# A change to a kernel

A Trainium2 kernel in raw Bass. Each change is traced through the code before it is run; then its result is given, and at the end why.

## The inputs

The reference program's inputs, by name, type and shape:

~~~text
x: float32 [8, 256, 256]
ctx_1024: float32 [8, 256, 256]
mask_BxS2_bk0: bool [8, 256]
L0_xattn_sa_wq: float32 [256, 1024]
L0_xattn_sa_wk: float32 [256, 1024]
L0_xattn_sa_wv: float32 [256, 1024]
L0_xattn_sa_wo: float32 [1024, 256]
L0_xattn_sa_bo: float32 [256]
L0_xattn_ca_wq: float32 [256, 1024]
L0_xattn_ca_wk: float32 [256, 1024]
L0_xattn_ca_wv: float32 [256, 1024]
L0_xattn_ca_wo: float32 [1024, 256]
L0_xattn_ca_bo: float32 [256]
L0_xattn_ln1_g: float32 [256]
L0_xattn_ln1_b: float32 [256]
L0_xattn_ln2_g: float32 [256]
L0_xattn_ln2_b: float32 [256]
L0_xattn_ln3_g: float32 [256]
L0_xattn_ln3_b: float32 [256]
L0_xattn_fc1_w: float32 [256, 1024]
L0_xattn_fc1_b: float32 [1024]
L0_xattn_fc2_w: float32 [1024, 256]
L0_xattn_fc2_b: float32 [256]
L0_ffn_w1s: float32 [256, 1024]
L0_ffn_w2s: float32 [256, 1024]
L0_ffn_w3s: float32 [1024, 256]
L0_ffn_W1: float32 [8, 256, 1024]
L0_ffn_W2: float32 [8, 256, 1024]
L0_ffn_W3: float32 [8, 1024, 256]
L0_ffn_Wg: float32 [256, 8]
~~~

## The kernel

This version passes the check below. Parts that the changes do not touch are left out, as marked.

~~~python
from contextlib import ExitStack
import concourse.bass as bass
from concourse import mybir
F32 = mybir.dt.float32
F32R = mybir.dt.float32r
BF16 = mybir.dt.bfloat16
I32 = mybir.dt.int32
U8 = mybir.dt.uint8
ACT = mybir.ActivationFunctionType
ALU = mybir.AluOpType
AX = mybir.AxisListType
P = 128
B, S, D = 8, 256, 256
T = B * S
H, DH = 16, 64
INNER = H * DH
FF = 1024
E = 8
KC = D // P
ST = S // P
PAIRS = H // 2
GROUPS = 4
HG = H // GROUPS
FC = FF // P
EPS = 1e-5
SCALE = DH ** -0.5
MASKED = -(2.0 ** 126)
LOWEST = -3.0e38
SLOT = 256
SLOTS = T // SLOT + E - 1
TT = T // P
class Links:
    def __init__(self, eng, sem, per_turn=0, turn=0, before=0):
        self.eng, self.sem, self.per_turn, self.turn, self.before, self.n = eng, sem, per_turn, turn, before, 0
    def mark(self, ins):
        ins.then_inc(self.sem, 1)
        self.n += 1
    def join(self):
        self.eng.wait_ge(self.sem, self.turn * self.per_turn + (self.before + self.n))
    def __call__(self, ins):
        self.mark(ins)
        self.join()
    def close(self):
        assert self.n == self.per_turn, (self.n, self.per_turn)
def product(pe, out, stationary, moving, start, stop):
    (wh, wl), (mh, ml) = stationary, moving
    pe.matmul(out, wl, mh, start=start, stop=False, skip_group_check=True)
    pe.matmul(out, wh, ml, start=False, stop=False, skip_group_check=True)
    return pe.matmul(out, wh, mh, start=False, stop=stop, skip_group_check=True)
def make_identity(pool, ident, sem):
    pool.memset(ident, 0.0).then_inc(sem, 1)
    pool.wait_ge(sem, 1)
    pool.affine_select(out=ident, in_=ident, compare_op=ALU.not_equal, fill=1.0, base=0,
                       pattern=[[-1, P]], channel_multiplier=1).then_inc(sem, 1)
def layer_norm(dve, link, gate, x, out, work, squares, stat, veps_ready, rstd_ready, rstd_at, g=None, beta=None):
    n = x.shape[1]
    total, nmean, ssq, veps, rstd = (stat[:, k, 0:n] for k in range(5))
    link(dve.tensor_reduce(total, x, AX.X, ALU.add))
    link(dve.tensor_scalar(nmean, total, -1.0 / D, None, ALU.mult))
    for t in range(n):
        link.mark(dve.tensor_scalar(work[:, t, :], x[:, t, :], nmean[:, t:t + 1], None, ALU.add))
    for t in range(n):
        link.join()
        dve.sem_inc(gate, 1)
        link.mark(dve.tensor_tensor_reduce(squares[:, t, :], work[:, t, :], work[:, t, :], 1.0, 0.0,
                                           ALU.mult, ALU.add, ssq[:, t:t + 1]))
    link.join()
    dve.tensor_scalar(veps, ssq, 1.0 / D, EPS, ALU.mult, ALU.add).then_inc(veps_ready, 1)
    dve.wait_ge(rstd_ready, rstd_at)
    for t in range(n):
        if g is None:
            link.mark(dve.tensor_scalar(out[:, t, :], work[:, t, :], rstd[:, t:t + 1], None, ALU.mult))
        else:
            link.mark(dve.scalar_tensor_tensor(out=out[:, t, :], in0=work[:, t, :],
                                               scalar=rstd[:, t:t + 1], in1=g, op0=ALU.mult, op1=ALU.mult))
# ... lines 76 to 80 left out
def norm_links(n, affine):
    return 2 + 3 * n + (n if affine else 0)
def load_weights(nc, weights, prefix):
    PIECE = 2048
    with ExitStack() as ctx:
# ... lines 86 to 90 left out
        for w, (hi, lo) in weights:
            k, n = w.shape
            step = PIECE // n
            for c in range(0, k // P, step):
                pieces.append((w.rearrange("(c p) n -> p c n", p=P)[:, c:c + step, :], n,
                               hi[:, c * n:(c + step) * n], lo[:, c * n:(c + step) * n]))
        with nc.Block() as block:
            @block.sync
            def _(sp):
                for i, (src, n, _, _) in enumerate(pieces):
                    if i >= 3:
                        sp.wait_ge(lo_ready, i - 2)
                    sp.dma_start(raw[i % 3][:, :].rearrange("p (c n) -> p c n", n=n), src).then_inc(landed[i % 3], 16)
            @block.scalar
            def _(act):
                for i, (_, _, hi, _) in enumerate(pieces):
                    act.wait_ge(landed[i % 3], 16 * (i // 3 + 1))
                    act.activation(hi, raw[i % 3][:, :], ACT.Copy).then_inc(hi_ready, 1)
            @block.vector
            def _(dve):
                for i, (_, _, hi, lo) in enumerate(pieces):
                    dve.wait_ge(hi_ready, i + 1)
                    dve.tensor_tensor(lo, raw[i % 3][:, :], hi.bitcast(F32), ALU.subtract).then_inc(lo_ready, 1)
def attention(nc, name, cross, x_rows, ctx_rows, mask, wq, wk, wv, wo, bo, g, beta, out_rows):
    with ExitStack() as ctx:
        def sb(n, shape, dt=F32):
            return ctx.enter_context(nc.sbuf_tensor(f"{name}_{n}", shape, dt))
        def psum(n):
            return ctx.enter_context(nc.psum_tensor(f"{name}_{n}", [P, 512], F32))
        def sem(n):
            return ctx.enter_context(nc.semaphore(f"{name}_{n}"))
        def split(n, shape):
            return sb(n + "_hi", shape, F32R), sb(n + "_lo", shape, F32R)
        WQ, WK, WV, WO = (split(n, [P, KC * INNER]) for n in ("wq", "wk", "wv", "wo"))
        load_weights(nc, list(zip((wq, wk, wv, wo), (WQ, WK, WV, WO))), name)
        def wpart(W, c, a, b):
            return tuple(w[:, c * INNER + a:c * INNER + b] for w in W)
        NSRC = 2 if cross else 1
        xin = [sb(f"xin{i}", [P, ST, D]) for i in range(NSRC)]
        qrow = sb("qrow", [P, ST, D]) if not cross else xin[0]
        resid = sb("resid", [P, ST, D])
        XT = [split(f"xt{i}", [P, KC, S]) for i in range(NSRC)]
        QT, KVT = XT[0], XT[-1]
        VP = split("vpad", [P, 2, ST, HG, P])
        QK = split("qk", [P, 2, 2, S])
        SM = sb("scores", [P, 2, ST, S])
        PR = sb("probs", [P, 2, ST, S])
        PT = split("probs_t", [P, 2, ST, S])
        OT = split("heads_t", [P, PAIRS, S])
        y, ywork, yout = sb("y", [P, ST, D]), sb("ywork", [P, ST, D]), sb("yout", [P, ST, D])
        mask8, maskf = sb("mask8", [P, T], U8), sb("maskf", [P, S])
        bo_b, g_b, beta_b = sb("bo_b", [P, D]), sb("g_b", [P, D]), sb("beta_b", [P, D])
        ident = sb("ident", [P, P])
        mx, nb, sums, inv = (sb(n, [P, 2, ST]) for n in ("mx", "nb", "sums", "inv"))
        stat, statx = sb("stat", [P, 5, ST]), sb("statx", [P, 5, ST])
        mhalf = sb("mhalf", [P, ST])
        ps_pj = [psum(f"ps_pj{i}") for i in range(2)]
        ps_s = [psum(f"ps_s{i}") for i in range(2)]
        ps_t = [psum(f"ps_t{i}") for i in range(2)]
        ps_pv, ps_aux = psum("ps_pv"), psum("ps_aux")
        const_in, id_ready, pad_ready, half_ready = sem("const_in"), sem("id_ready"), sem("pad_ready"), sem("half_ready")
        x_in = [sem(f"x_in{i}") for i in range(NSRC)]
        y_stored, y_ready = sem("y_stored"), sem("y_ready")
        resid_ready, qrow_ready = sem("resid_ready"), sem("qrow_ready")
        tr_done, tr_hi, tr_lo = sem("tr_done"), sem("tr_hi"), sem("tr_lo")
        pj_done, pj_hi, pj_lo = sem("pj_done"), sem("pj_hi"), sem("pj_lo")
        s_done, max_ready, exp_ready, norm_ready = sem("s_done"), sem("max_ready"), sem("exp_ready"), sem("norm_ready")
        inv_ready, norm2_ready = sem("inv_ready"), sem("norm2_ready")
        t_done, t_hi, t_lo = sem("t_done"), sem("t_hi"), sem("t_lo")
        pv_done, o_hi, o_lo = sem("pv_done"), sem("o_hi"), sem("o_lo")
        out_done, out_used = sem("out_done"), sem("out_used")
        veps_ready, rstd_ready = sem("veps_ready"), sem("rstd_ready")
# ... lines 163 to 178 stand in the diff
            for dst, src in ((bo_b, bo), (g_b, g), (beta_b, beta)):
                sp.dma_start(dst[:, :], src.partition_broadcast(P)).then_inc(const_in, 16)
            sp.dma_start(mask8[:, :], mask.rearrange("b s -> (b s)").partition_broadcast(P)).then_inc(const_in, 16)
        @block.gpsimd
        def _(pool):
            make_identity(pool, ident[:, :], id_ready)
            pool.memset(mhalf[:, :], -0.5).then_inc(half_ready, 1)
# ... lines 186 to 411 stand in the diff
                    for t in range(ST):
                        for odd in range(2):
                            last = dve.tensor_tensor(vpad_half(VP[1], k, t, odd), v_half(ps_pj[m % 2], t, odd),
                                                     vpad_half(VP[0], k, t, odd).bitcast(F32), ALU.subtract)
                else:
                    last = dve.tensor_tensor(QK[1][:, k % 2, :, :].rearrange("p a s -> p (a s)"), ps_pj[m % 2][:, :],
# ... lines 418 to 441 stand in the diff
                    last = dve.tensor_scalar(PR[:, n % 2, t, :], PR[:, n % 2, t, :], inv[:, n % 2, t:t + 1], None, ALU.mult)
                last.then_inc(norm2_ready, 1)
            def lo_of_probs(b, n):
                dve.wait_ge(t_hi, H * b + n + 1)
                dve.tensor_tensor(PT[1][:, n % 2, :, :].rearrange("p a s -> p (a s)"), ps_t[n % 2][:, :],
                                  PT[0][:, n % 2, :, :].rearrange("p a s -> p (a s)").bitcast(F32),
                                  ALU.subtract).then_inc(t_lo, 1)
            def lo_of_pair(b, pair):
                dve.wait_ge(o_hi, PAIRS * b + pair + 1)
                dve.tensor_tensor(OT[1][:, pair, :], ps_pv[:, 0:S], OT[0][:, pair, :].bitcast(F32),
                                  ALU.subtract).then_inc(o_lo, 1)
            def residual_sum(link, b):
                dve.wait_ge(out_done, b + 1)
                dve.wait_ge(resid_ready, ST * (b + 1))
                link(dve.tensor_tensor(y[:, :, :].rearrange("p t d -> p (t d)"), ps_aux[:, :],
                                       resid[:, :, :].rearrange("p t d -> p (t d)"), ALU.add))
                dve.sem_inc(out_used, 1)
            def output_norm(link, b):
# ... lines 460 to 498 stand in the diff
        partial_rows, slot_rows):
    NT, N, BLOCKS = 4, 512, T // 512
    with ExitStack() as ctx:
        def sb(n, shape, dt=F32):
            return ctx.enter_context(nc.sbuf_tensor(f"{name}_{n}", shape, dt))
        def psum(n):
            return ctx.enter_context(nc.psum_tensor(f"{name}_{n}", [P, 512], F32))
        def sem(n):
            return ctx.enter_context(nc.semaphore(f"{name}_{n}"))
        def split(n, shape):
            return sb(n + "_hi", shape, F32R), sb(n + "_lo", shape, F32R)
        FC1, FC2, W1, W2, W3 = (split(n, [P, 2048]) for n in ("fc1", "fc2", "w1", "w2", "w3"))
        load_weights(nc, list(zip((fc1, fc2, w1s, w2s, w3s), (FC1, FC2, W1, W2, W3))), name)
        WG, wg_raw = split("wg", [P, KC * E]), sb("wg_raw", [P, KC, E])
        hin, xin = sb("hin", [P, NT, D]), sb("xin", [P, NT, D])
        XT = split("xt", [P, KC, N])
        GT = split("gt", [P, FC, N])
        G, A = sb("g", [P, 2, N]), sb("a", [P, 2, N])
        y, ywork, ynorm, squares = (sb(n, [P, NT, D]) for n in ("y", "ywork", "ynorm", "squares"))
        x2, xn2, part = (sb(n, [P, NT, D]) for n in ("x2", "xn2", "part"))
        b1, b2_b, g_b, beta_b = sb("b1", [P, FC]), sb("b2_b", [P, D]), sb("g_b", [P, D]), sb("beta_b", [P, D])
        ident, zeros, stat, mhalf = sb("ident", [P, P]), sb("zeros", [P, 768]), sb("stat", [P, 5, NT]), sb("mhalf", [P, NT])
        ps_u, ps_v, ps_d = ([psum(f"ps_{k}{i}") for i in range(2)] for k in "uvd")
        ps_l = psum("ps_l")
        const_in, wg_in, id_ready, half_ready = sem("const_in"), sem("wg_in"), sem("id_ready"), sem("half_ready")
        zero_ready, zeroed = sem("zero_ready"), sem("zeroed")
        h_in, x_in, rows_used = sem("h_in"), sem("x_in"), sem("rows_used")
        xn2_ready, part_ready, xn2_stored, part_stored = sem("xn2_ready"), sem("part_ready"), sem("xn2_stored"), sem("part_stored")
        tr_done, tr_hi, tr_lo = sem("tr_done"), sem("tr_hi"), sem("tr_lo")
        up_done, gelu_ready, act_lo = sem("up_done"), sem("gelu_ready"), sem("act_lo")
        down_done, logits_done, wg_ready = sem("down_done"), sem("logits_done"), sem("wg_ready")
        veps_ready, rstd_ready = sem("veps_ready"), sem("rstd_ready")
        dve_links, dve_gate, pool_gate = sem("dve_links"), sem("dve_gate"), sem("pool_gate")
        block = ctx.enter_context(nc.Block())
        @block.sync
        def _(sp):
            for dst, src in ((b2_b, fc2_b), (g_b, g), (beta_b, beta)):
                sp.dma_start(dst[:, :], src.partition_broadcast(P)).then_inc(const_in, 16)
            with nc.allow_non_contiguous_dma(reason="1024 biases, once"):
                sp.dma_start(b1[:, :], fc1_b.rearrange("(m p) -> p m", p=P)).then_inc(const_in, 16)
# ... lines 539 to 545 left out
        def _(pool):
            make_identity(pool, ident[:, :], id_ready)
# ... lines 548 to 550 left out
            def load(t):
                pool.dma_start(hin[:, :, :], h_rows(t)).then_inc(h_in, 16)
                pool.dma_start(xin[:, :, :], x_rows(t)).then_inc(x_in, 16)
            load(0)
            with pool.Fori(0, BLOCKS) as t:
                for k in range(2):
                    pool.wait_ge(veps_ready, 2 * t + k + 1)
                    pool.tensor_tensor(stat[:, 4, :], stat[:, 3, :], mhalf[:, :], ALU.pow).then_inc(rstd_ready, 1)
                    if k == 0:
                        pool.wait_ge(rows_used, t + 1)
                        pool.sem_inc(pool_gate, 1)
                        load(pool.snap((t + 1) % BLOCKS))
                pool.wait_ge(xn2_ready, t + 1)
                pool.sem_inc(pool_gate, 1)
                pool.dma_start(normed_rows(t), xn2[:, :, :]).then_inc(xn2_stored, 16)
                pool.wait_ge(part_ready, t + 2)
                pool.sem_inc(pool_gate, 1)
                pool.dma_start(partial_rows(t), part[:, :, :]).then_inc(part_stored, 16)
                pool.wait_ge(xn2_stored, 16 * (t + 1))
                pool.sem_inc(pool_gate, 1)
                pool.wait_ge(part_stored, 16 * (t + 1))
                pool.sem_inc(pool_gate, 1)
            pool.wait_ge(h_in, 16 * (BLOCKS + 1))
            pool.wait_ge(x_in, 16 * (BLOCKS + 1))
        @block.tensor
        def _(pe):
            pe.wait_ge(id_ready, 2)
            pe.wait_ge(wg_ready, 2)
            with pe.Fori(0, BLOCKS) as t:
                for k, (src, ups, down) in enumerate(((hin, ((FC1, ps_u),), FC2), (xn2, ((W1, ps_u), (W2, ps_v)), W3))):
# ... lines 581 to 585 left out
                    for c in range(KC):
                        for i in range(NT):
                            last = pe.transpose(ps_d[c][:, i * P:(i + 1) * P], src[:, i, c * P:(c + 1) * P], ident[:, :])
                        last.then_inc(tr_done, 1)
                    pe.wait_ge(tr_lo, 2 * KC * t + KC * (k + 1))
                    if k:
                        for i in range(NT):
                            for c in range(KC):
                                last = product(pe, ps_l[:, i * E:(i + 1) * E], tuple(w[:, c, i * P:(i + 1) * P] for w in XT),
                                               tuple(w[:, c * E:(c + 1) * E] for w in WG), c == 0 and i == 0, c == KC - 1)
                        last.then_inc(logits_done, 1)
                    for m in range(FC):
                        if m >= 2:
                            pe.wait_ge(act_lo, 2 * FC * t + FC * k + m - 1)
                        for W, bank in ups:
                            for c in range(KC):
                                last = product(pe, bank[m % 2][:, :], tuple(w[:, c * FF + m * P:c * FF + (m + 1) * P] for w in W),
                                               tuple(w[:, c, :] for w in XT), c == 0, c == KC - 1)
                        last.then_inc(up_done, 1)
                    for m in range(FC):
                        pe.wait_ge(act_lo, 2 * FC * t + FC * k + m + 1)
                        for i in range(NT):
                            last = product(pe, ps_d[i // 2][:, (i % 2) * D:(i % 2 + 1) * D],
                                           tuple(w[:, m, i * P:(i + 1) * P] for w in GT),
                                           tuple(w[:, m * D:(m + 1) * D] for w in down), m == 0 and i % 2 == 0, m == FC - 1)
                    last.then_inc(down_done, 1)
        @block.scalar
        def _(act):
            act.wait_ge(const_in, 64)
            act.wait_ge(wg_in, 16)
            act.activation(WG[0][:, :], wg_raw[:, :, :].rearrange("p c e -> p (c e)"), ACT.Copy).then_inc(wg_ready, 1)
            with act.Fori(0, BLOCKS) as t:
                for k in range(2):
                    for c in range(KC):
                        act.wait_ge(tr_done, 2 * KC * t + KC * k + c + 1)
                        act.activation(XT[0][:, c, :], ps_d[c][:, :], ACT.Copy).then_inc(tr_hi, 1)
                    for m in range(FC):
# ... lines 623 to 625 left out
                        act.activation(G[:, m % 2, :], ps_u[m % 2][:, :], ACT.Gelu,
                                       bias=b1[:, m:m + 1] if k == 0 else 0.0).then_inc(gelu_ready, 1)
        @block.vector
        def _(dve):
            per_turn = FC + 2 + NT + norm_links(NT, True) + 1 + norm_links(NT, False) + 2 * FC + 1 + 2
# ... lines 631 to 633 left out
            dve.wait_ge(const_in, 64)
            dve.sem_inc(part_ready, 1)
            with dve.Fori(0, BLOCKS) as t:
                link = Links(dve, dve_links, per_turn, t)
                for k in range(2):
                    for c in range(KC):
# ... lines 640 to 676 left out
def route(nc, logits, position, slot_expert, normed, slot_rows):
    with ExitStack() as ctx:
        def sb(n, shape, dt=F32):
            return ctx.enter_context(nc.sbuf_tensor(f"route_{n}", shape, dt))
        def sem(n):
            return ctx.enter_context(nc.semaphore(f"route_{n}"))
        rows = sb("rows", [P, TT, D])
        expert_no, slot_no, step_no = sb("expert_no", [P, TT, E]), sb("slot_no", [P, SLOTS, E]), sb("step_no", [P, E, T // SLOT])
        before, ones = sb("before", [P, P], BF16), sb("ones", [P, P], BF16)
        top, key, first = sb("top", [P, TT]), sb("key", [P, TT, E]), sb("first", [P, TT])
# ... lines 687 to 691 left out
        rows_in, consts, pool_links, dve_links = sem("rows_in"), sem("consts"), sem("pool_links"), sem("dve_links")
# ... lines 693 to 755 left out
def experts(nc, slot_expert, w1, w2, w3, slot_rows, slot_out):
    with ExitStack() as ctx:
        def sb(n, shape, dt=F32):
            return ctx.enter_context(nc.sbuf_tensor(f"moe_{n}", shape, dt))
# ... lines 760 to 766 left out
        xin, yout, ident = sb("xin", [P, NT, D]), sb("yout", [P, NT, D]), sb("ident", [P, P])
# ... lines 768 to 770 left out
        ps_u, ps_v, ps_d, ps_t = [psum(f"u{i}") for i in range(2)], [psum(f"v{i}") for i in range(2)], psum("d"), psum("t")
        raw_in = [sem(f"raw_in{i}") for i in range(3)]
        w_hi, w_lo = [sem(f"w_hi{i}") for i in range(3)], [sem(f"w_lo{i}") for i in range(3)]
        id_ready, x_in, tr_done, tr_hi, tr_lo = sem("id_ready"), sem("x_in"), sem("tr_done"), sem("tr_hi"), sem("tr_lo")
        up_done, gelu_ready, act_lo, down_done = sem("up_done"), sem("gelu_ready"), sem("act_lo"), sem("down_done")
        y_ready, y_stored, dve_links = sem("y_ready"), sem("y_stored"), sem("dve_links")
        sp_gate, pool_gate, yout_free = sem("sp_gate"), sem("pool_gate"), sem("yout_free")
# ... lines 778 to 782 left out
            def load(slot):
                e = sp.value_load(slot_expert[0:1, bass.ds(slot, 1)], min_val=0, max_val=E - 1)
                for k in range(3):
                    n = srcs[k].shape[3]
                    sp.dma_start(raw[:, k, :].rearrange("p (o c n) -> p o c n", o=1, n=n), srcs[k][:, bass.ds(e, 1), :, :])\
                        .then_inc(raw_in[k], 16)
# ... lines 789 to 797 left out
            def load(s):
                pool.dma_start(xin[:, :, :], slot_rows[bass.ds(s * SLOT, SLOT), :].rearrange("(t p) d -> p t d", p=P))\
                    .then_inc(x_in, 16)
# ... lines 801 to 803 left out
            def store(s):
                pool.wait_ge(y_ready, s + 2)
                pool.sem_inc(pool_gate, 1)
                pool.dma_start(slot_out[bass.ds(s * SLOT, SLOT), :].rearrange("(t p) d -> p t d", p=P), yout[:, :, :])\
                    .then_inc(y_stored, 16)
# ... lines 809 to 830 left out
            def transposes(at):
                pe.wait_ge(x_in, 16 * at)
                for c in range(KC):
                    for t in range(NT):
                        last = pe.transpose(ps_t[:, c * SLOT + t * P:c * SLOT + (t + 1) * P], xin[:, t, c * P:(c + 1) * P], ident[:, :])
                last.then_inc(tr_done, 1)
# ... lines 837 to 865 left out
            def hi_of_transposes(at):
                act.wait_ge(tr_done, at)
                act.activation(XT[0][:, :, :].rearrange("p c s -> p (c s)"), ps_t[:, :], ACT.Copy).then_inc(tr_hi, 1)
# ... lines 869 to 893 left out
            def lo_of_transposes(at):
                dve.wait_ge(tr_hi, at)
                dve.tensor_tensor(XT[1][:, :, :].rearrange("p c s -> p (c s)"), ps_t[:, :],
                                  XT[0][:, :, :].rearrange("p c s -> p (c s)").bitcast(F32), ALU.subtract).then_inc(tr_lo, 1)
# ... lines 898 to 906 left out
            def store(s):
                dve.wait_ge(down_done, s + 1)
                dve.wait_ge(yout_free, s + 1)
                dve.tensor_copy(yout[:, :, :].rearrange("p t d -> p (t d)"), ps_d[:, :]).then_inc(y_ready, 1)
# ... lines 911 to 924 left out
        rows = ctx.enter_context(nc.sbuf_tensor("comb_rows", [P, TT, D], F32))
# ... lines 926 to 988 left out
~~~

## The check

Each version is built for the chip and then run in the instruction-level simulator with its race detector on. The run must end, and the outputs must be finite and agree with the reference within bounds. A version can fail by a data race, a semaphore race, a deadlock, NaN or inf, wrong values, a read of memory that it has not written, or a refusal by the build. The simulator fills memory that was never written with NaN and refuses most reads of bytes that still belong to an earlier tile.

## Change 1, to the kernel above

~~~diff
--- before.py
+++ after.py
@@ -163,16 +163,32 @@
         vepsx_ready, rstdx_ready = sem("vepsx_ready"), sem("rstdx_ready")
         dve_links, dve_gate, pool_gate = sem("dve_links"), sem("dve_gate"), sem("pool_gate")
         NPJ = GROUPS + PAIRS
-        PJ = [("v", 0, -1), ("qk", 0, -1), ("qk", 1, -1)]
-        for n in range(H):
-            if n % HG == 1 and n // HG + 1 < GROUPS:
+        PJ = [("v", 0, H - 3), ("qk", 0, H - 3), ("qk", 1, H - 1)]
+        for n in range(H - 3):
+            if n % HG == 1:
                 PJ.append(("v", n // HG + 1, n))
-            if n % 2 == 1 and (n + 3) // 2 < PAIRS:
+            if n % 2 == 1:
                 PJ.append(("qk", (n + 3) // 2, n))
+        AHEAD = 3
         assert len(PJ) == NPJ
-        NORM_AT, PREPARE_AT = 3, H // 2
-        def projections(step):
-            return [(m, what, k) for m, (what, k, at) in enumerate(PJ) if at == step]
+        OUT_AT, SUM_AT, RESID_AT, LOAD_AT, NORM_AT, STORE_AT, PREPARE_AT, TRANSPOSE_AT = 1, 2, 3, 4, 4, 5, 7, H - 5
+        def projections(step, last):
+            return [(int(m < AHEAD), m, what, k) for m, (what, k, at) in enumerate(PJ)
+                    if at == step and not (last and m < AHEAD)]
+        def projected(what, k):
+            return 1 + next(m for m, x in enumerate(PJ) if x[:2] == (what, k))
+        def ahead(b, n, last):
+            if n < H:
+                return [(b, n)]
+            return [] if last else [(b + 1, n - H)]
+        def wait(eng, sem, value):
+            if not (isinstance(value, int) and value <= 0):
+                eng.wait_ge(sem, value)
+        def turns(eng, turn):
+            turn(0, True, False)
+            with eng.Fori(1, B - 1) as b:
+                turn(b, False, False)
+            turn(B - 1, False, True)
         block = ctx.enter_context(nc.Block())
         @block.sync
         def _(sp):
@@ -186,226 +202,221 @@
             for vp in VP:
                 pool.memset(vp[:, :, :, :, :].rearrange("p a b c d -> p (a b c d)").bitcast(F32), 0.0).then_inc(pad_ready, 1)
             pool.wait_ge(half_ready, 1)
-            def load(rows, first=False):
+            def load(b):
                 for i, src in enumerate((x_rows, ctx_rows)[:NSRC]):
-                    pool.dma_start(xin[i][:, :, :], src(rows)).then_inc(x_in[i], 16)
+                    pool.dma_start(xin[i][:, :, :], src(b)).then_inc(x_in[i], 16)
             def power(st, ready, done, at):
                 pool.wait_ge(ready, at)
                 pool.tensor_tensor(st[:, 4, :], st[:, 3, :], mhalf[:, :], ALU.pow).then_inc(done, 1)
-            load(0)
-            if not cross:
-                power(statx, vepsx_ready, rstdx_ready, 1)
-            pool.wait_ge(const_in, 64)
             def normalise(b, n):
                 pool.wait_ge(inv_ready, H * b + n + 1)
                 pool.sem_inc(pool_gate, 1)
                 pool.tensor_scalar(PR[:, n % 2, 0, :], PR[:, n % 2, 0, :], inv[:, n % 2, 0:1], None, ALU.mult)\
                     .then_inc(norm_ready, 1)
-            def turn(b, first=False):
-                normalise(b, 0)
+            def store(b):
+                pool.wait_ge(y_ready, b + 1)
+                pool.sem_inc(pool_gate, 1)
+                pool.dma_start(out_rows(b), yout[:, :, :]).then_inc(y_stored, 16)
+            def turn(b, first, last):
                 for n in range(H):
-                    if n + 1 < H:
-                        normalise(b, n + 1)
-                    if n == 1:
+                    for at in ahead(b, n + 1, last):
+                        normalise(*at)
+                    if n == RESID_AT:
                         pool.wait_ge(qrow_ready, b + 1)
                         pool.wait_ge(out_used, b + 1)
                         for t in range(ST):
                             pool.tensor_tensor(resid[:, t, :], qrow[:, t, :], bo_b[:, :], ALU.add).then_inc(resid_ready, 1)
-                    if n == 2:
+                    if n == LOAD_AT and not last:
                         pool.wait_ge(resid_ready, ST * (b + 1))
                         pool.wait_ge(tr_done, NSRC * (b + 1))
                         pool.sem_inc(pool_gate, 1)
-                        load(pool.snap((b + 1) % B) if not first else 1)
+                        load(b + 1)
                     if n == NORM_AT and not first:
                         power(stat, veps_ready, rstd_ready, b)
-                    if n == PREPARE_AT and not cross:
+                    if n == STORE_AT and not first:
+                        store(b - 1)
+                    if n == PREPARE_AT and not cross and not last:
                         power(statx, vepsx_ready, rstdx_ready, b + 2)
-                    if n == NORM_AT + 1 and not first:
-                        pool.wait_ge(y_ready, b)
-                        pool.sem_inc(pool_gate, 1)
-                        pool.dma_start(out_rows(b - 1), yout[:, :, :]).then_inc(y_stored, 16)
                     if n == H - 2 and not first:
                         pool.wait_ge(y_stored, 16 * b)
                         pool.sem_inc(pool_gate, 1)
-            turn(0, True)
-            with pool.Fori(1, B) as b:
-                turn(b)
+            load(0)
+            if not cross:
+                power(statx, vepsx_ready, rstdx_ready, 1)
+            pool.wait_ge(const_in, 64)
+            normalise(0, 0)
+            turns(pool, turn)
             power(stat, veps_ready, rstd_ready, B)
-            pool.wait_ge(y_ready, B)
-            pool.dma_start(out_rows(B - 1), yout[:, :, :]).then_inc(y_stored, 16)
+            store(B - 1)
             pool.wait_ge(y_stored, 16 * B)
-            for i in range(NSRC):
-                pool.wait_ge(x_in[i], 16 * (B + 1))
         @block.tensor
         def _(pe):
-            def transposes(at):
+            def transposes(b):
                 for i in range(NSRC):
                     if cross:
-                        pe.wait_ge(x_in[i], 16 * at)
+                        pe.wait_ge(x_in[i], 16 * (b + 1))
                     else:
-                        pe.wait_ge(qrow_ready, at)
+                        pe.wait_ge(qrow_ready, b + 1)
                     if i:
-                        pe.wait_ge(tr_lo, NSRC * (at - 1) + i)
+                        pe.wait_ge(tr_lo, NSRC * b + i)
                     src = (qrow if i == 0 else xin[i])
                     for c in range(KC):
                         for t in range(ST):
                             last = pe.transpose(ps_aux[:, c * S + t * P:c * S + (t + 1) * P],
                                                 src[:, t, c * P:(c + 1) * P], ident[:, :])
                     last.then_inc(tr_done, 1)
-            pe.wait_ge(id_ready, 2)
-            transposes(1)
-            with pe.Fori(0, B) as b:
+            def project(b, m, what, k):
+                bank = ps_pj[m % 2]
                 pe.wait_ge(tr_lo, NSRC * (b + 1))
-                def project(m, what, k):
-                    bank = ps_pj[m % 2]
-                    if m >= 2:
-                        pe.wait_ge(pj_lo, NPJ * b + m - 1)
-                    if what == "v":
-                        for t in range(ST):
-                            for c in range(KC):
-                                last = product(pe, bank[:, t * 256:(t + 1) * 256],
-                                               tuple(w[:, c, t * P:(t + 1) * P] for w in KVT),
-                                               wpart(WV, c, k * 256, (k + 1) * 256), c == 0 and t == 0, c == KC - 1)
-                    else:
-                        for j, (W, X) in enumerate(((WQ, QT), (WK, KVT))):
-                            for c in range(KC):
-                                last = product(pe, bank[:, j * S:(j + 1) * S], wpart(W, c, k * P, (k + 1) * P),
-                                               tuple(x[:, c, :] for x in X), c == 0 and j == 0, c == KC - 1)
-                    last.then_inc(pj_done, 1)
-                def scores(n):
-                    pair, r = n // 2, DH * (n % 2)
-                    pe.wait_ge(pj_lo, NPJ * b + 1 + PJ.index(next(x for x in PJ if x[:2] == ("qk", pair))))
-                    if n >= 2:
-                        pe.wait_ge(max_ready, H * b + n - 1)
+                wait(pe, pj_lo, NPJ * b + m - 1)
+                if what == "v":
                     for t in range(ST):
-                        last = product(pe, ps_s[n % 2][:, t * S:(t + 1) * S],
-                                       tuple(w[r:r + DH, pair % 2, 0, t * P:(t + 1) * P] for w in QK),
-                                       tuple(w[r:r + DH, pair % 2, 1, :] for w in QK), t == 0, t == ST - 1)
-                    last.then_inc(s_done, 1)
-                def transpose_probs(n):
-                    pe.wait_ge(norm_ready, H * b + n + 1)
-                    pe.wait_ge(norm2_ready, H * b + n + 1)
-                    if n >= 2:
-                        pe.wait_ge(t_lo, H * b + n - 1)
-                    for j in range(ST):
-                        for t in range(ST):
-                            last = pe.transpose(ps_t[n % 2][:, j * S + t * P:j * S + (t + 1) * P],
-                                                PR[:, n % 2, t, j * P:(j + 1) * P], ident[:, :])
-                    last.then_inc(t_done, 1)
-                def attend(n):
-                    pe.wait_ge(t_lo, H * b + n + 1)
-                    if n % HG == 0:
-                        pe.wait_ge(pj_lo, NPJ * b + 1 + PJ.index(next(x for x in PJ if x[:2] == ("v", n // HG))))
-                    if n % 2 == 0 and n >= 2:
-                        pe.wait_ge(o_lo, PAIRS * b + n // 2)
-                    for j in range(ST):
-                        last = product(pe, ps_pv[:, 0:S], tuple(v[:, n // HG % 2, j, n % HG, :] for v in VP),
-                                       tuple(p[:, n % 2, j, :] for p in PT),
-                                       n % 2 == 0 and j == 0, n % 2 == 1 and j == ST - 1)
-                    last.then_inc(pv_done, 1)
-                for m, what, k in projections(-1):
-                    project(m, what, k)
-                scores(0)
-                scores(1)
-                for n in range(H):
-                    for m, what, k in projections(n):
-                        project(m, what, k)
-                    if n + 2 < H:
-                        scores(n + 2)
-                    transpose_probs(n)
-                    if n:
-                        attend(n - 1)
-                pe.wait_ge(out_used, b + 1)
-                transposes(b + 2)
-                attend(H - 1)
+                        for c in range(KC):
+                            last = product(pe, bank[:, t * 256:(t + 1) * 256],
+                                           tuple(w[:, c, t * P:(t + 1) * P] for w in KVT),
+                                           wpart(WV, c, k * 256, (k + 1) * 256), c == 0 and t == 0, c == KC - 1)
+                else:
+                    for j, (W, X) in enumerate(((WQ, QT), (WK, KVT))):
+                        for c in range(KC):
+                            last = product(pe, bank[:, j * S:(j + 1) * S], wpart(W, c, k * P, (k + 1) * P),
+                                           tuple(x[:, c, :] for x in X), c == 0 and j == 0, c == KC - 1)
+                last.then_inc(pj_done, 1)
+            def scores(b, n):
+                pair, r = n // 2, DH * (n % 2)
+                pe.wait_ge(pj_lo, NPJ * b + projected("qk", pair))
+                wait(pe, max_ready, H * b + n - 1)
+                for t in range(ST):
+                    last = product(pe, ps_s[n % 2][:, t * S:(t + 1) * S],
+                                   tuple(w[r:r + DH, pair % 2, 0, t * P:(t + 1) * P] for w in QK),
+                                   tuple(w[r:r + DH, pair % 2, 1, :] for w in QK), t == 0, t == ST - 1)
+                last.then_inc(s_done, 1)
+            def transpose_probs(b, n):
+                pe.wait_ge(norm_ready, H * b + n + 1)
+                pe.wait_ge(norm2_ready, H * b + n + 1)
+                wait(pe, t_lo, H * b + n - 1)
+                for j in range(ST):
+                    for t in range(ST):
+                        last = pe.transpose(ps_t[n % 2][:, j * S + t * P:j * S + (t + 1) * P],
+                                            PR[:, n % 2, t, j * P:(j + 1) * P], ident[:, :])
+                last.then_inc(t_done, 1)
+            def attend(b, n):
+                pe.wait_ge(t_lo, H * b + n + 1)
+                if n % HG == 0:
+                    pe.wait_ge(pj_lo, NPJ * b + projected("v", n // HG))
+                if n % 2 == 0:
+                    wait(pe, o_lo, PAIRS * b + n // 2)
+                for j in range(ST):
+                    last = product(pe, ps_pv[:, 0:S], tuple(v[:, n // HG % 2, j, n % HG, :] for v in VP),
+                                   tuple(p[:, n % 2, j, :] for p in PT),
+                                   n % 2 == 0 and j == 0, n % 2 == 1 and j == ST - 1)
+                last.then_inc(pv_done, 1)
+            def output(b):
                 pe.wait_ge(o_lo, PAIRS * (b + 1))
-                pe.wait_ge(tr_lo, NSRC * (b + 2))
                 for t in range(ST):
                     for c in range(PAIRS):
                         last = product(pe, ps_aux[:, t * D:(t + 1) * D], tuple(o[:, c, t * P:(t + 1) * P] for o in OT),
                                        tuple(w[:, c * D:(c + 1) * D] for w in WO), c == 0 and t == 0, c == PAIRS - 1)
                 last.then_inc(out_done, 1)
+            def turn(b, first, last):
+                for n in range(H):
+                    for later, m, what, k in projections(n, last):
+                        project(b + later, m, what, k)
+                    for at in ahead(b, n + 2, last):
+                        scores(*at)
+                    transpose_probs(b, n)
+                    if n:
+                        attend(b, n - 1)
+                    elif not first:
+                        attend(b - 1, H - 1)
+                    if n == OUT_AT and not first:
+                        output(b - 1)
+                    if n == TRANSPOSE_AT and not last:
+                        pe.wait_ge(out_used, b + 1)
+                        transposes(b + 1)
+            pe.wait_ge(id_ready, 2)
+            transposes(0)
+            for m in range(AHEAD):
+                project(0, m, *PJ[m][:2])
+            scores(0, 0)
+            scores(0, 1)
+            turns(pe, turn)
+            attend(B - 1, H - 1)
+            output(B - 1)
         def vpad_half(vp, g, t, odd):
             return vp[:, g % 2, t, odd:HG:2, DH * odd:DH * odd + DH]
         def v_half(bank, t, odd):
             return bank[:, t * 256:(t + 1) * 256].rearrange("p (h d) -> p h d", d=DH)[:, odd:HG:2, :]
         @block.scalar
         def _(act):
-            def hi_of_transposes(at):
+            def hi_of_transposes(b):
                 for i in range(NSRC):
-                    act.wait_ge(tr_done, NSRC * (at - 1) + i + 1)
+                    act.wait_ge(tr_done, NSRC * b + i + 1)
                     act.activation(XT[i][0][:, :, :].rearrange("p c s -> p (c s)"), ps_aux[:, :], ACT.Copy).then_inc(tr_hi, 1)
-            hi_of_transposes(1)
+            def hi_of_projection(b, m, what, k):
+                act.wait_ge(pj_done, NPJ * b + m + 1)
+                if what == "v":
+                    wait(act, pv_done, H * b + HG * (k - 1))
+                    for t in range(ST):
+                        for odd in range(2):
+                            last = act.activation(vpad_half(VP[0], k, t, odd), v_half(ps_pj[m % 2], t, odd), ACT.Copy)
+                else:
+                    wait(act, s_done, H * b + 2 * (k - 1))
+                    last = act.activation(QK[0][:, k % 2, :, :].rearrange("p a s -> p (a s)"), ps_pj[m % 2][:, :], ACT.Copy)
+                last.then_inc(pj_hi, 1)
+            def exps(b, n):
+                act.wait_ge(max_ready, H * b + n + 1)
+                wait(act, t_done, H * b + n - 1)
+                for t in range(ST):
+                    last = act.activation(PR[:, n % 2, t, :], SM[:, n % 2, t, :], ACT.Exp,
+                                          bias=nb[:, n % 2, t:t + 1], scale=SCALE, accum_out=sums[:, n % 2, t:t + 1])
+                last.then_inc(exp_ready, 1)
+            def hi_of_probs(b, n):
+                act.wait_ge(t_done, H * b + n + 1)
+                wait(act, pv_done, H * b + n - 1)
+                act.activation(PT[0][:, n % 2, :, :].rearrange("p a s -> p (a s)"), ps_t[n % 2][:, :], ACT.Copy).then_inc(t_hi, 1)
+            def hi_of_pair(b, pair):
+                act.wait_ge(pv_done, H * b + 2 * pair + 2)
+                if pair == 0:
+                    wait(act, out_done, b)
+                act.activation(OT[0][:, pair, :], ps_pv[:, 0:S], ACT.Copy).then_inc(o_hi, 1)
+            def turn(b, first, last):
+                for n in range(H):
+                    for later, m, what, k in projections(n, last):
+                        hi_of_projection(b + later, m, what, k)
+                    hi_of_probs(b, n)
+                    if n >= 2 and n % 2 == 0:
+                        hi_of_pair(b, n // 2 - 1)
+                    elif n == 0 and not first:
+                        hi_of_pair(b - 1, PAIRS - 1)
+                    for at in ahead(b, n + 2, last):
+                        exps(*at)
+                    if n == TRANSPOSE_AT and not last:
+                        hi_of_transposes(b + 1)
+            hi_of_transposes(0)
             act.wait_ge(pad_ready, 2)
-            with act.Fori(0, B) as b:
-                def hi_of_projection(m, what, k):
-                    act.wait_ge(pj_done, NPJ * b + m + 1)
-                    if what == "v":
-                        if k >= 2:
-                            act.wait_ge(pv_done, H * b + HG * (k - 1))
-                        for t in range(ST):
-                            for odd in range(2):
-                                last = act.activation(vpad_half(VP[0], k, t, odd), v_half(ps_pj[m % 2], t, odd), ACT.Copy)
-                    else:
-                        if k >= 2:
-                            act.wait_ge(s_done, H * b + 2 * (k - 1))
-                        last = act.activation(QK[0][:, k % 2, :, :].rearrange("p a s -> p (a s)"), ps_pj[m % 2][:, :], ACT.Copy)
-                    last.then_inc(pj_hi, 1)
-                def exps(n):
-                    act.wait_ge(max_ready, H * b + n + 1)
-                    if n >= 2:
-                        act.wait_ge(t_done, H * b + n - 1)
-                    for t in range(ST):
-                        last = act.activation(PR[:, n % 2, t, :], SM[:, n % 2, t, :], ACT.Exp,
-                                              bias=nb[:, n % 2, t:t + 1], scale=SCALE, accum_out=sums[:, n % 2, t:t + 1])
-                    last.then_inc(exp_ready, 1)
-                def hi_of_probs(n):
-                    act.wait_ge(t_done, H * b + n + 1)
-                    if n >= 2:
-                        act.wait_ge(pv_done, H * b + n - 1)
-                    act.activation(PT[0][:, n % 2, :, :].rearrange("p a s -> p (a s)"), ps_t[n % 2][:, :], ACT.Copy).then_inc(t_hi, 1)
-                def hi_of_pair(pair):
-                    act.wait_ge(pv_done, H * b + 2 * pair + 2)
-                    if pair == 0:
-                        act.wait_ge(out_used, b + 1)
-                    act.activation(OT[0][:, pair, :], ps_pv[:, 0:S], ACT.Copy).then_inc(o_hi, 1)
-                for m, what, k in projections(-1):
-                    hi_of_projection(m, what, k)
-                exps(0)
-                exps(1)
-                for n in range(H):
-                    for m, what, k in projections(n):
-                        hi_of_projection(m, what, k)
-                    hi_of_probs(n)
-                    if n >= 2 and n % 2 == 0:
-                        hi_of_pair(n // 2 - 1)
-                    if n + 2 < H:
-                        exps(n + 2)
-                hi_of_transposes(b + 2)
-                hi_of_pair(PAIRS - 1)
+            for m in range(AHEAD):
+                hi_of_projection(0, m, *PJ[m][:2])
+            exps(0, 0)
+            exps(0, 1)
+            turns(act, turn)
+            hi_of_pair(B - 1, PAIRS - 1)
         @block.vector
         def _(dve):
             per_turn = 1 + 2 * H + 1 + norm_links(ST, True) + (0 if cross else norm_links(ST, False))
-            start = 0 if cross else norm_links(ST, False)
-            def lo_of_transposes(at):
+            def lo_of_transposes(b):
                 for i in range(NSRC):
-                    dve.wait_ge(tr_hi, NSRC * (at - 1) + i + 1)
+                    dve.wait_ge(tr_hi, NSRC * b + i + 1)
                     dve.tensor_tensor(XT[i][1][:, :, :].rearrange("p c s -> p (c s)"), ps_aux[:, :],
                                       XT[i][0][:, :, :].rearrange("p c s -> p (c s)").bitcast(F32),
                                       ALU.subtract).then_inc(tr_lo, 1)
-            def prepare(link, at):
-                dve.wait_ge(x_in[0], 16 * at)
-                if cross:
-                    dve.sem_inc(qrow_ready, 1)
-                else:
+            def prepare(link, b):
+                dve.wait_ge(x_in[0], 16 * (b + 1))
+                if not cross:
                     layer_norm(dve, link, dve_gate, xin[0][:, :, :], qrow, ywork, xin[0], statx, vepsx_ready,
-                               rstdx_ready, at)
-                    dve.sem_inc(qrow_ready, 1)
-            prepare(Links(dve, dve_links), 1)
-            dve.wait_ge(const_in, 64)
-            dve.sem_inc(out_used, 1)
-            lo_of_transposes(1)
-            dve.wait_ge(pad_ready, 2)
+                               rstdx_ready, b + 1)
+                dve.sem_inc(qrow_ready, 1)
+            def build_mask(link, b):
+                link(dve.tensor_scalar(maskf[:, :], mask8[:, bass.ds(b * S, S)], MASKED, None, ALU.mult))
             def lo_of_projection(b, m, what, k):
                 dve.wait_ge(pj_hi, NPJ * b + m + 1)
                 if what == "v":
@@ -418,24 +429,22 @@
                                              QK[0][:, k % 2, :, :].rearrange("p a s -> p (a s)").bitcast(F32),
                                              ALU.subtract)
                 last.then_inc(pj_lo, 1)
-            def masked_max(b, link, n):
+            def masked_max(link, b, n):
                 dve.wait_ge(s_done, H * b + n + 1)
                 dve.sem_inc(dve_gate, 1)
-                if n >= 2:
-                    dve.wait_ge(exp_ready, H * b + n - 1)
-                    dve.sem_inc(dve_gate, 1)
+                wait(dve, exp_ready, H * b + n - 1)
+                dve.sem_inc(dve_gate, 1)
                 for t in range(ST):
                     link.mark(dve.tensor_tensor_reduce(SM[:, n % 2, t, :], ps_s[n % 2][:, t * S:(t + 1) * S],
                                                        maskf[:, :], 1.0, LOWEST, ALU.add, ALU.max,
                                                        mx[:, n % 2, t:t + 1]))
                 link.join()
                 dve.tensor_scalar(nb[:, n % 2, :], mx[:, n % 2, :], -SCALE, None, ALU.mult).then_inc(max_ready, 1)
-            def invert(b, n):
+            def normalise(b, n):
                 dve.wait_ge(exp_ready, H * b + n + 1)
                 dve.sem_inc(dve_gate, 1)
-                if n >= 2:
-                    dve.wait_ge(norm_ready, H * b + n - 1)
-                    dve.sem_inc(dve_gate, 1)
+                wait(dve, norm_ready, H * b + n - 1)
+                dve.sem_inc(dve_gate, 1)
                 dve.reciprocal(inv[:, n % 2, :], sums[:, n % 2, :]).then_inc(inv_ready, 1)
                 dve.wait_ge(inv_ready, H * b + n + 1)
                 for t in range(1, ST):
@@ -460,39 +469,52 @@
                 layer_norm(dve, link, dve_gate, y[:, :, :], yout, ywork, y, stat, veps_ready, rstd_ready,
                            b + 1, g_b[:, :], beta_b[:, :])
                 dve.sem_inc(y_ready, 1)
-            def turn(b, link, first=False):
-                link(dve.tensor_scalar(maskf[:, :], mask8[:, bass.ds(b * S, S)], MASKED, None, ALU.mult))
-                for m, what, k in projections(-1):
-                    lo_of_projection(b, m, what, k)
-                masked_max(b, link, 0)
-                masked_max(b, link, 1)
-                if not first:
-                    residual_sum(link, b - 1)
-                invert(b, 0)
-                for n in range(H):
-                    for m, what, k in projections(n):
-                        lo_of_projection(b, m, what, k)
-                    if n + 1 < H:
-                        invert(b, n + 1)
-                    lo_of_probs(b, n)
-                    if n + 2 < H:
-                        masked_max(b, link, n + 2)
-                    if n >= 2 and n % 2 == 0:
-                        lo_of_pair(b, n // 2 - 1)
-                    if n == NORM_AT and not first:
-                        output_norm(link, b - 1)
-                    if n == PREPARE_AT:
-                        prepare(link, b + 2)
-                lo_of_transposes(b + 2)
-                lo_of_pair(b, PAIRS - 1)
-            link = Links(dve, dve_links, before=start)
-            turn(0, link, True)
-            start += link.n
-            with dve.Fori(1, B) as b:
-                link = Links(dve, dve_links, per_turn, b - 1, start)
-                turn(b, link)
+            def turn_with(link):
+                def turn(b, first, last):
+                    for n in range(H):
+                        for later, m, what, k in projections(n, last):
+                            lo_of_projection(b + later, m, what, k)
+                        for at in ahead(b, n + 1, last):
+                            normalise(*at)
+                        lo_of_probs(b, n)
+                        if n == H - 2 and not last:
+                            build_mask(link, b + 1)
+                        for at in ahead(b, n + 2, last):
+                            masked_max(link, *at)
+                        if n >= 2 and n % 2 == 0:
+                            lo_of_pair(b, n // 2 - 1)
+                        elif n == 0 and not first:
+                            lo_of_pair(b - 1, PAIRS - 1)
+                        if n == SUM_AT and not first:
+                            residual_sum(link, b - 1)
+                        if n == NORM_AT and not first:
+                            output_norm(link, b - 1)
+                        if n == PREPARE_AT and not last:
+                            prepare(link, b + 1)
+                        if n == TRANSPOSE_AT and not last:
+                            lo_of_transposes(b + 1)
+                return turn
+            link = Links(dve, dve_links)
+            prepare(link, 0)
+            dve.wait_ge(const_in, 64)
+            dve.sem_inc(out_used, 1)
+            lo_of_transposes(0)
+            dve.wait_ge(pad_ready, 2)
+            build_mask(link, 0)
+            for m in range(AHEAD):
+                lo_of_projection(0, m, *PJ[m][:2])
+            masked_max(link, 0, 0)
+            masked_max(link, 0, 1)
+            normalise(0, 0)
+            turn_with(link)(0, True, False)
+            before = link.n
+            with dve.Fori(1, B - 1) as b:
+                link = Links(dve, dve_links, per_turn, b - 1, before)
+                turn_with(link)(b, False, False)
                 link.close()
-            link = Links(dve, dve_links, before=start + (B - 1) * per_turn)
+            link = Links(dve, dve_links, before=before + (B - 2) * per_turn)
+            turn_with(link)(B - 1, False, True)
+            lo_of_pair(B - 1, PAIRS - 1)
             residual_sum(link, B - 1)
             output_norm(link, B - 1)
 def mlp(nc, name, x_rows, h_rows, fc1, fc1_b, fc2, fc2_b, g, beta, w1s, w2s, w3s, wg, logits, normed_rows,
~~~

### Trace

1. Hunks in order.
- - Schedule: `PJ` becomes a 12-entry list whose first three entries (`AHEAD`) belong to the next batch; changes `projections`, adds `*_AT` constants and helpers `projected`, `ahead`, `wait`, `turns`.
- Pool: `load(b)`, `store(b)`, `normalise` one head ahead across batches; touches `xin`, `resid`, `PR`, `yout`, `x_in`, `y_stored`.
- PE: `scores`, `project`, `attend`, `output` cross the batch edge; touches `ps_pj`, `ps_s`, `ps_t`, `ps_pv`, `ps_aux`.
- ACT: hi parts likewise; `XT`, `VP`, `QK`, `PT`, `OT`. `hi_of_pair` now waits on `out_done` where it waited on `out_used`.
- DVE: mask built at head 14, residual at 2, norm at 4, `prepare` at 7, transposes at 11; links recounted, last batch peeled.

2. `PJ` by hand: m0 v0@13, m1 qk0@13, m2 qk1@15, then m3 v1@1, m4 qk2@1, m5 qk3@3, m6 v2@5, m7 qk4@5, m8 qk5@7, m9 v3@9, m10 qk6@9, m11 qk7@11. That is 12 = `NPJ`, so the assert holds. All three engines use the same list in the same order, so the counts on `pj_done`, `pj_hi` and `pj_lo` agree. The last batch drops m<3 because no batch follows it.

3. Can `ps_pj` be overwritten early at the edge? `wait(pe, pj_lo, NPJ * b + m - 1)`: m0 of b+1 waits 12b+11, so m10 (bank 0) is subtracted. m1 waits 12b+12, so m11 (bank 1) is done. For batch 0, m0 and m1 give ints -1 and 0 and are skipped on untouched banks; m2 waits 1.

4. Can `VP` lose a group still in use? v0 of b+1 writes slot 0, held by group 2 (heads 8-11). ACT waits `pv_done` at 16(b+1)-4 = 16b+12, and `attend(11)` is issued at head 12. v1 at head 1 writes slot 1 and waits 16b, which is `attend(b-1,15)`, issued at head 0. v2 waits 16b+4 and v3 waits 16b+8. The lo write follows `pj_hi`, so it inherits these. Closed. Readers: `attend(4)` at step 5 waits `pj_lo` 12b+4, and v1 was projected at step 1.

5. `QK`: qk0 of b+1 takes slot 0, last read by pair 6; it waits `s_done` 16b+14, through head 13. qk1 at step 15 waits 16b+16, through `scores(15)` issued at step 13. In the new batch qk2 at step 1 waits 16b+2. `scores(b+1,0)` at step 14 waits `pj_lo` 12(b+1)+2, and both projections were issued at step 13. `scores(b,2)` at the next step 0 waits for m2. Closed.

6. Does `XT` get replaced while batch b still reads it? The last reader is qk7 at step 11, ahead of `transposes(b + 1)` at the end of that step. ACT writes `XT` only after `tr_done`, carried by the last transpose; the Trainium skill states matmuls complete in program order on TensorE. `project(b+1, 0)` then waits `tr_lo` at NSRC*(b+2).

7. `ps_aux` has two uses. `output(b-1)` at step 1 has no `tr_lo` wait any more: is it open? PE already passed `tr_lo` NSRC*(b+1) in `project(b,0)` during the previous batch's step 13 (or the prologue), so ACT and DVE have read the bank. The return direction: `transposes(b+1)` waits `out_used` b+1, which is one initial increment plus residual sums 0..b-1. For b=0 the value 1 is there. Closed both ways. The epilogue `output(B-1)` follows the residual read of batch 6, since batch 7's pool waited `out_used` 8 before its `resid_ready`; more directly, the question is whether PE itself is ordered.

8. That last point needs correction: batch 7 runs no transposes, so PE never waits `out_used` 8 itself. PE's `output(7)` waits `o_lo` 64. DVE performs `residual_sum(link, 6)` at step 2 of batch 7, whose `link(...)` joins before later DVE work; `lo_of_pair(7,7)` increments `o_lo` to 64 afterwards. The read of `ps_aux` therefore finished before `output(7)`. In middle turns the explicit wait does it.

9. `OT`: pair 0 is rewritten at step 2 after `wait(act, out_done, b)`, when `output(b-1)` at PE step 1 is finished. The DVE half follows `o_hi`. `ps_pv`: `attend(b,0)` waits `o_lo` 8b, met by pair 7 at ACT and DVE step 0. `attend(2)` waits 8b+1.

10. Score chain across the edge: `scores(b+1,0)` waits `max_ready` 16b+15, so head 14's maximum has read bank 0. `masked_max(b+1,0)` waits `exp_ready` 16b+15 before `SM` slot 0. `exps(b+1,0)` waits `t_done` 16b+15 before `PR` and `sums`. `normalise` waits `norm_ready` through head 14 before `inv`. `hi_of_probs(b+1,0)` waits `pv_done` 16b+15 before `PT`. All parities match. In batch 0 only heads 0 and 1 skip, with no earlier reader.

11. `maskf`: head 15's maxima run at step 13 and end with `link.join()`. `build_mask(link, b + 1)` at step 14 precedes `masked_max(b+1,0)`, and `link(...)` joins again. The slice ends at (b+2)*256, at most 2048.

12. Links: a middle turn has 1 mask, 32 maxima, 1 sum, the affine norm and, without `cross`, the plain one; this is `per_turn`. `Fori(1, B - 1)` makes 6 trips, and the last turn starts at `before + 6 * per_turn`. `link.close()` checks the middle.

13. Input buffers: `load(b+1)` at step 4 waits `resid_ready` 2(b+1) and `tr_done` NSRC*(b+1), the readers of `xin` (cross) and `qrow`. `prepare(b+1)` waits that DMA, so its `qrow` write follows the old readers too. The dropped trailing `x_in` waits go with the dropped wraparound load; batch 7's load is consumed by DVE and PE. Each `x_in` has one DMA in flight.

14. `yout`: pool waits `y_stored` 16b at step 14, then raises `rstd_ready` in the next turn, and DVE writes `yout` only after that. `resid` at step 3 waits `out_used` b+1. Both close. The end of `layer_norm` (lines 76 to 80) is left out; it is unaltered.

15. Deadlock. Step 4: DVE does `normalise(5)` before `output_norm`, so pool's `normalise(5)` completes and its `power` answers. Step 7: `normalise(8)` precedes `prepare`, and the load was sent at step 4. Step 11: `scores(13)` precedes PE's transposes; ACT's `exps(13)` and DVE's `masked_max(13)` precede their transpose parts. In cross, PE's second source waits for `tr_lo` of the first, which needs only those. Step 1: PE's `output(b-1)` needs DVE and ACT step 0 only, which need `attend(b-1,15)` at PE step 0. Pool's step 3 needs DVE step 2, which needs that output. No cycle appears.

16. Weighing: no fault survives. The riskiest access is PE's final `output(B - 1)` into `ps_aux`, ordered by DVE's join in `residual_sum` before `o_lo` reaches 64. What remains is builder behaviour on `load(b + 1)` without `snap`; `out_rows(b - 1)` already passed such an expression. The forecast is a pass.

Verdict before the run: it passes the check (chance of passing: 85 in 100).

### Result

The version passed the check.

## Why change 1 passed

A near version deadlocked:

~~~text
DeadlockException: Deadlock detected!
simulate(): machine quiescent with 41 timeline(s) still parked — deadlock:
  core 0 I-2179: parked on SemWait { wait: SyncWait { sync_type: semaphore, id: 131, ant_name: Some("sa_o_lo"), wait_mode: sem_ge_imm, wait_value: Some(64), wait_reg: None }, receive_overhead_ns: 29 }
  core 0 I-2196: parked on DeviceA
~~~

From that version to this one:

~~~diff
--- before.py
+++ after.py
@@ -515,4 +515,5 @@
             link = Links(dve, dve_links, before=before + (B - 2) * per_turn)
             turn_with(link)(B - 1, False, True)
+            lo_of_pair(B - 1, PAIRS - 1)
             residual_sum(link, B - 1)
             output_norm(link, B - 1)
~~~

Batch seven most easily breaks where the steady turn hands work to a next turn that does not exist. Pair 7 of each batch is closed at head 0 of the following turn, by `elif n == 0 and not first: lo_of_pair(b - 1, PAIRS - 1)`. The last batch has no following turn, so each engine needs its own epilogue call: `attend(B - 1, H - 1)` on PE, `hi_of_pair(B - 1, PAIRS - 1)` on ACT and `lo_of_pair(B - 1, PAIRS - 1)` on DVE.

The deciding rule is in the code. `output(b)` waits `o_lo` at `PAIRS * (b + 1)`, 64 for b = 7, and only `lo_of_pair` increments `o_lo`, once per pair. With the call the count is 8 * 8 = 64; without it, 63.

The near version differs by that one line, and its message shows I-2179 parked on `sa_o_lo` at 64. The largest `o_lo` wait in `attend` is 8 * 7 + 7 = 63, so this is `output(B - 1)`. By the code DVE would then wait in `residual_sum(link, B - 1)` for `out_done` 8. The message is cut off before naming that wait, so that part is likely.

On a chip. No chip run of this version is shown, and a pass in the simulator leaves that open.

The trace in hindsight. The forecast was right. Step 8 decided it: "`lo_of_pair(7,7)` increments `o_lo` to 64 afterwards" names the line and value the near version lacks, although it was used there to order `ps_aux`. The weak reason at the end of step 7, the pool's `out_used` 8, is no wait of PE itself; step 8 corrected it. Step 15 walked the middle turns for deadlock and did not repeat the epilogue count, where the near version failed. Recounts of `PJ`, the `pj_lo` values, six middle trips and `per_turn` agree with the code. Step 14 leaned on the left-out end of `layer_norm`. The result settles step 16's doubt: `load(b + 1)` builds without `snap`.

To carry over. When a loop is skewed so that a batch's last piece is finished in the next turn, check that every engine repeats that piece after the last turn, by counting each semaphore to the final wait, here `o_lo` to 64.
